# A change to a kernel

A Trainium2 kernel in raw Bass. Each change is traced through the code before it is run; then its result is given, and at the end why.

## The inputs

From the reference program:

~~~python
kernel_name = 'mk_audio_tower_d1_tok_audfeat768_r4_ad7947'
~~~

The reference program's inputs, by name, type and shape:

~~~text
x: float32 [32, 375, 192]
L0_tok_gamma: float32 [192]
L0_tok_beta: float32 [192]
L0_tok_w: float32 [192]
L0_tok_b: float32 [1]
L0_attn_w_qkv: float32 [192, 576]
L0_attn_b_qkv: float32 [576]
L0_attn_w_l: float32 [12, 12]
L0_attn_b_l: float32 [12]
L0_attn_w_w: float32 [12, 12]
L0_attn_b_w: float32 [12]
L0_attn_w_proj: float32 [192, 192]
L0_attn_b_proj: float32 [192]
L0_ffn_router_w: float32 [8, 192]
L0_ffn_Wg: float32 [8, 768, 192]
L0_ffn_Wu: float32 [8, 768, 192]
L0_ffn_Wd: float32 [8, 192, 768]
~~~

## The kernel

This version passes the check below. Parts that the changes do not touch are left out, as marked.

~~~python
import concourse.bass as bass
from concourse import mybir
from contextlib import ExitStack
F32 = mybir.dt.float32
F32R = mybir.dt.float32r
U32 = mybir.dt.uint32
I32 = mybir.dt.int32
ALU = mybir.AluOpType
ACT = mybir.ActivationFunctionType
AX = mybir.AxisListType
B, N, C = 32, 375, 192
KEEP = int(N * 0.7)
H, D = 12, 16
E, F = 8, 768
EPS = 1e-5
SCALE = D ** -0.5
TPP = 3
NP = N // TPP
XW = C + 2
X_RING = 3
AHEAD = 3
TILE = 88
SIZES = [TILE, TILE, KEEP - 2 * TILE]
CH = C // 2
QT = 10
ROWS = H * QT
RT = -(-KEEP // QT)
LAST = KEEP - QT * (RT - 1)
QP = RT * QT
P_RING = 6
Z_RING = 5
CA = 128
CB = C - CA
DUP = CA + 2 * CB
LAG_T = 4
SPLIT = (RT + 1) // 2
HALVES = ((0, SPLIT, 0, SPLIT * QT), (SPLIT, RT - SPLIT, SPLIT * QT, KEEP - SPLIT * QT))
# ... lines 38 to 46 left out
GW = GT * ROWS
BL_ROWS = (CB, CB + 32)
# ... lines 49 to 53 left out
def columns(table, name):
    names = list(table)
    at = sum(table[n] for n in names[:names.index(name)])
    return slice(at, at + table[name])
T = B * KEEP
REGION = -(-T // 128) * 128
TILES = (2 * T + E * 127) // 128
TILES += TILES % 2
SLOTS = -(-(E * REGION + (TILES + 2) * 128) // 128 ** 2) * 128 ** 2
PARTS = 3
PF = F // PARTS
BLANKS = SLOTS // 128 ** 2
PAIRS = TILES // 2 + 1
def build(nc, x, tok, early_w, late_w, WgT, WuT, WdT, out, xs, who, n_rows):
    outer = ExitStack()
    with outer:
# ... lines 70 to 78 left out
        ones = sb("ones", [128, 128])
        upper = sb("upper", [TILE, TILE])
        iota8 = sb("iota8", [TILE, 3, E])
        valid = sb("valid", [TILE, 3, E])
        run = sb("run", [TILE, E])
# ... lines 84 to 103 left out
        qh = alloc(att, "qh", [128, 4, RT * ROWS], F32R)
        kT = alloc(att, "kT", [128, 2 * 4 * KEEP], F32R)
# ... lines 106 to 111 left out
        prob = alloc(att, "prob", [128, P_RING, 3 * TILE])
        wz = alloc(att, "wz", [128, Z_RING, ROWS])
        hnT = alloc(att, "hnT", [128, 3, KEEP], F32R)
        hn = alloc(att, "hn", [TILE, 3, DUP])
        x_in = alloc(att, "x_in", [TILE, 3, XW])
# ... lines 117 to 147 left out
        idc = alloc(att, "idc", [TILE, 3], side="right")
# ... lines 149 to 153 left out
        hres = alloc(att, "hres", [TILE, 3, C], side="right")
        n2 = alloc(att, "n2", [TILE, 3, C], side="right")
# ... lines 156 to 161 left out
        lg = alloc(att, "lg", [TILE, 3, E], side="right")
# ... lines 163 to 173 left out
        slot_u = alloc(att, "slot_u", [TILE, 2, 3], U32, side="right")
        who_out = alloc(att, "who_out", [TILE, 2, 3, 2], U32, side="right")
# ... lines 176 to 193 left out
        dve_passed, pool_passed = sem("dve_passed"), sem("pool_passed")
        pool_c = sem("pool_c")
        consts_ready = sem("consts_ready")
        x_loaded = [sem(f"x_loaded{i}") for i in range(X_RING)]
        tok_loaded = sem("tok_loaded")
        dve_prep, dve_stat, dve_rank, pool_sel = sem("dve_prep"), sem("dve_stat"), sem("dve_rank"), sem("pool_sel")
# ... lines 200 to 203 left out
        prep_ready = sem("prep_ready")
        x_in_loaded = sem("x_in_loaded")
        x_res_loaded, x_res_ready = sem("x_res_loaded"), sem("x_res_ready")
        hn_ready, hnT_psum, hnT_ready = sem("hn_ready"), sem("hnT_psum"), sem("hnT_ready")
# ... lines 208 to 223 left out
        slots_ready, ids_sent = sem("slots_ready"), sem("ids_sent")
        blank_ready = sem("blank_ready")
        ids_zeroed = sem("ids_zeroed")
# ... lines 227 to 245 left out
        class Chain:
            def __init__(self, eng, signal, per):
                self.eng, self.sem, self.per, self.n, self.base = eng, signal, per, 0, 0
            def start(self, n):
                self.base, self.n = n * self.per, 0
            def mark(self, ins):
                self.n += 1
                ins.then_inc(self.sem, 1)
            def sync(self, apart=None):
                if apart is not None:
                    wait_apart(self.eng, self.sem, self.base + self.n, apart)
                else:
                    self.eng.wait_ge(self.sem, self.base + self.n)
            def link(self, ins):
                self.mark(ins)
                self.sync()
            def end(self):
                assert self.n == self.per, (self.n, self.per)
        def wait_apart(eng, signal, value, passed):
            eng.wait_ge(signal, value)
            eng.sem_inc(passed, 1)
        def wait(eng, signal, value):
            if not isinstance(value, int) or value > 0:
                eng.wait_ge(signal, value)
# ... lines 270 to 273 left out
        def batches_ahead(eng, body, between=None):
            for b in range(B):
                body(b, b % 2, b > 0, True, b < B - 1, b < B - 2)
            if between is not None:
                between()
            body(B, B % 2, True, False, False, False)
        def w_blocks(j):
            pairs = []
            for i in range(2):
                pairs.append((lambda w, c=i * DUP: w[:, c:c + CA], w_raw[:, j, i * C:i * C + CA]))
                pairs.append((lambda w, c=i * DUP + CA: w[:, c:c + 2 * CB].rearrange("p (a q) -> p a q", a=2),
                              w_raw[:, j, i * C + CA:i * C + C].unsqueeze(1).to_broadcast([128, 2, CB])))
            pairs.append((lambda w: w[:, 2 * DUP:2 * DUP + C], w_raw[:, j, 2 * C:3 * C]))
            return pairs
# ... lines 288 to 294 stand in the diff
        def lagging(b, r, lag, prev, this):
            if r >= lag:
                return [(b, r - lag)] if this else []
            return [(b - 1, r - lag + RT)] if prev else []
        SCORES, TURNED, VALUES = (0, 1, 5), (2, 3), 4
        def score_bank(r):
# ... lines 301 to 307 left out
        def halves(b, r, step, nxt, this, prev):
            own = [(b, g, j) for (g, j), at in HALF_SLOTS.items() if at[step] == r + RT and this and prev]
            own += [(b, g, j) for g, at in FIRST_HALVES.items() for j in range(2) if at[step] == r and this and not prev]
            return own + [(b + 1, g, j) for (g, j), at in HALF_SLOTS.items() if at[step] == r and nxt]
        def value_steps(b, r, prev, this):
            steps = [(bb, p, r - AV[p]) for bb, p, have in ((b, 0, this), (b - 1, 1, prev)) if have]
            return [(bb, p, s) for bb, p, s in steps if 0 <= s < QUADS]
        def values_over(b, r, prev, this):
            return [(bb, p) for bb, p, have in ((b, 0, this), (b - 1, 1, prev)) if have and r == VALUES_OUT[p]]
        @block.sync
        def _(sp):
            sp.sem_inc(h_stored, 32)
            sp.sem_inc(n_stored, 64)
            xv = x.rearrange("b (p t) c -> p b t c", t=TPP)
            def load_rows(s):
# ... lines 323 to 328 stand in the diff
            sp.dma_start(late[:], late_w).then_inc(w_loaded, 16)
            def load_x(b):
                sp.dma_start(x_in[:, 0:2, :], xs[bass.ds(b * N, 2 * TILE), :].rearrange("(t p) w -> p t w", p=TILE)).then_inc(x_in_loaded, 16)
                sp.dma_start(x_in[0:SIZES[2], 2, :], xs[bass.ds(b * N + 2 * TILE, SIZES[2]), :]).then_inc(x_in_loaded, 16)
            def load_res(b):
                sp.dma_start(x_res[:, 0:2, :], xs[bass.ds(b * N, 2 * TILE), 0:C].rearrange("(t p) w -> p t w", p=TILE)).then_inc(x_res_loaded, 16)
                sp.dma_start(x_res[0:SIZES[2], 2, :], xs[bass.ds(b * N + 2 * TILE, SIZES[2]), 0:C]).then_inc(x_res_loaded, 16)
            def store(b):
                sp.wait_ge(hres_ready, b + 1)
                sp.dma_start(out[bass.ds(b * KEEP, 2 * TILE), :].rearrange("(t p) w -> p t w", p=TILE), hres[:, 0:2, :]).then_inc(h_stored, 16)
                sp.dma_start(out[tok_rows(b, 2), :], hres[0:SIZES[2], 2, :]).then_inc(h_stored, 16)
                sp.wait_ge(n2_ready, b + 1)
                for c, src in ((slice(0, C), slice(0, C)), (slice(C, DUP), slice(CA, C))):
                    sp.dma_start(n_rows[bass.ds(b * KEEP, 2 * TILE), c].rearrange("(t p) w -> p t w", p=TILE), n2[:, 0:2, src]).then_inc(n_stored, 16)
                    sp.dma_start(n_rows[tok_rows(b, 2), c], n2[0:SIZES[2], 2, src]).then_inc(n_stored, 16)
            def chosen(s):
                sp.wait_ge(scattered[s % X_RING], 16 * TPP * (s // X_RING + 1))
# ... lines 346 to 349 left out
            sp.wait_ge(hn_ready, 1)
            load_x(1)
            load_rows(X_RING + 1)
            sp.wait_ge(blank_ready, 1)
            for k in range(BLANKS):
                sp.dma_start(who.rearrange("(k p n) o -> k p n o", p=128, n=128)[k], nobody[:]).then_inc(ids_zeroed, 16)
            sp.dma_start(n_rows[T:T + 128, :], blank[:]).then_inc(ids_zeroed, 16)
            sp.dma_start(out[T:T + 128, :], blank[:, 0:C]).then_inc(ids_zeroed, 16)
            def body(b, odd, prev, this, nxt, nxt2):
                if nxt2:
                    chosen(b + 2)
                    sp.wait_ge(hn_ready, b + 2)
# ... lines 362 to 368 left out
            def load_weights(experts):
                for e in experts:
                    for k in range(2):
                        src = (WgT, WuT)[k][:, e * 2 * F:(e + 1) * 2 * F].rearrange("p (j f) -> p j f", j=2)
                        sp.dma_start(raw3[k][:, 1:3, e, :], src).then_inc(raw_loaded[k][e], 16)
            def heads_over():
                sp.wait_ge(u_psum, 2 * QUADS * B)
                sp.wait_ge(ids_zeroed, 16 * (BLANKS + 2))
# ... lines 377 to 379 left out
            sp.dma_start(wd[:], WdT).then_inc(wd_loaded, 16)
            sp.wait_ge(att_over, 4)
            sp.wait_ge(n_stored, 64 * B + 64)
            sp.wait_ge(h_stored, 32 * B + 32)
            sp.wait_ge(tab_ready, 1)
            sp.wait_ge(ids_sent, 16 * 6 * B)
            def load_who(i, s, n):
                at = sp.value_load(tile_at[0:1, bass.ds(i, 1)], min_val=0, max_val=SLOTS - 128)
                if not isinstance(n, int):
                    sp.wait_ge(who_loaded[s], 16 * n)
                sp.dma_start(who_all[:, bass.ds(2 * i, 2)], who[bass.ds(at, 128), :]).then_inc(who_loaded[s], 16)
# ... lines 391 to 395 left out
            sp.wait_ge(added, 16 * TILES)
        @block.gpsimd
        def _(pool):
            ch = Chain(pool, pool_c, 0)
            ch.link(pool.memset(ident[:], 0.0))
            ch.link(pool.affine_select(out=ident[:], in_=ident[:], compare_op=ALU.not_equal, fill=1.0, base=0,
                                       pattern=[[-1, 128]], channel_multiplier=1))
            ch.link(pool.memset(half[:], -0.5))
            ch.link(pool.memset(earlier[:], 1.0))
            for t in range(TPP):
                ch.link(pool.affine_select(out=earlier[:, t, :].rearrange("p (a q) -> p a q", a=TPP),
                                           in_=earlier[:, t, :].rearrange("p (a q) -> p a q", a=TPP),
                                           compare_op=ALU.is_gt, fill=0.0, base=t,
                                           pattern=[[-1, TPP], [-TPP, NP]], channel_multiplier=TPP))
            ch.link(pool.iota(row0[:], pattern=[[N, B]], base=0, channel_multiplier=0,
                              allow_small_or_imprecise_dtypes=True))
            pool.sem_inc(consts_ready, 1)
            sel_c = Chain(pool, pool_sel, 8)
            def sel_score(s):
                c = sel_c
                c.start(s)
                rstd = xr[:, s % X_RING, :, C + 1]
                wait_apart(pool, dots_ready, s + 1, pool_passed)
                c.link(pool.tensor_scalar(sve[:], rstd, EPS, None, ALU.add))
                c.link(pool.tensor_tensor(sra[:], sve[:], half[0:NP, :], ALU.pow))
                c.link(pool.tensor_tensor(srb[:], sra[:], sra[:], ALU.mult))
                c.mark(pool.tensor_tensor(srb[:], srb[:], sve[:], ALU.mult))
                c.sync(pool_passed)
                c.link(pool.tensor_scalar(srb[:], srb[:], -0.5, 0.5, ALU.mult, ALU.add))
                c.link(pool.tensor_tensor(srb[:], srb[:], sra[:], ALU.mult))
                c.link(pool.tensor_tensor(rstd, srb[:], sra[:], ALU.add))
                c.mark(pool.tensor_tensor(score[:, s % X_RING], dots[:, s % X_RING], rstd, ALU.mult))
                c.sync(pool_passed)
                pool.tensor_scalar(score[:, s % X_RING], score[:, s % X_RING], c0[:, 0:1], None, ALU.add).then_inc(score_ready, 1)
                pool.wait_ge(score_ready, s + 1)
                c.end()
            def scatter(s):
                wait_apart(pool, place_ready, s + 1, pool_passed)
# ... lines 434 to 463 stand in the diff
                ch.link(pool.memset(blank[:], 0.0))
                pool.sem_inc(blank_ready, 1)
                ch.link(pool.iota(base8[:], pattern=[[REGION, E]], base=0, channel_multiplier=0,
                                  allow_small_or_imprecise_dtypes=True))
                ch.link(pool.iota(tix[:], pattern=[[1, 3]], base=-1, channel_multiplier=2,
                                  allow_small_or_imprecise_dtypes=True))
                for n in range(3):
                    ch.link(pool.memset(octal[:, n:n + 1], float(8 ** n)))
                ch.link(pool.memset(sign[0:CB, :], 1.0))
                ch.link(pool.memset(sign[CB:CA, :], -1.0))
                ch.link(pool.memset(kept[0:CB, :], 0.0))
                ch.link(pool.memset(kept[CB:CA, :], 1.0))
                ch.link(pool.memset(upto8[:], 1.0))
# ... lines 477 to 492 stand in the diff
                n = tiles_of(g)
                for j in range(2):
                    pool.tensor_tensor(q_full[:, g % 2, j, 0:n * ROWS].rearrange("p (r h q) -> p r h q", r=n, h=H),
                                       qs[:, j, GT * QT * g:GT * QT * g + QT * n].rearrange("p (r q) -> p r q", r=n).unsqueeze(2).to_broadcast([128, n, H, QT]),
                                       wl[:, j, :].unsqueeze(1).unsqueeze(3).to_broadcast([128, n, H, QT]),
                                       ALU.mult).then_inc(q_full_ready, 1)
                pool.wait_ge(q_full_ready, 2 * k + 2)
            def k_again(b, odd):
                wait_apart(pool, kT_hi, b + 1, pool_passed)
                par = odd * 4 * KEEP
                pool.tensor_copy(kT[0:CB, par + 3 * KEEP:par + 4 * KEEP], kT[0:CB, par + 2 * KEEP:par + 3 * KEEP]).then_inc(kT_again, 1)
# ... lines 504 to 511 left out
            def normalize(b):
                c = norm_c
                c.start(b)
                wait_apart(pool, ve_ready, b + 1, pool_passed)
                c.link(pool.tensor_scalar(ve[:], mv2[:, :, 1], EPS, None, ALU.add))
                c.link(pool.tensor_tensor(ra[:], ve[:], half[0:TILE, :], ALU.pow))
                c.link(pool.tensor_tensor(rb[:], ra[:], ra[:], ALU.mult))
                c.mark(pool.tensor_tensor(rb[:], rb[:], ve[:], ALU.mult))
                c.sync(pool_passed)
                c.link(pool.tensor_scalar(rb[:], rb[:], -0.5, 0.5, ALU.mult, ALU.add))
                c.link(pool.tensor_tensor(rb[:], rb[:], ra[:], ALU.mult))
                c.link(pool.tensor_tensor(rb[:], rb[:], ra[:], ALU.add))
                wait(pool, n2T_psum, b)
                wait_apart(pool, n_stored, 64 * b + 64, pool_passed)
                for t in range(3):
                    ins = pool.tensor_scalar(n2[:, t, :], hres[:, t, :], mv2[:, t, 0:1], rb[:, t:t + 1], ALU.subtract, ALU.mult)
# ... lines 528 to 577 stand in the diff
            def gather(i, s, n):
                pool.wait_ge(who_loaded[s], 16 * n + 16)
                wait(pool, xgT_psum, i - 1)
                pool.tensor_copy(from_row[:, s:s + 1], who_all[:, bass.ds(2 * i, 1)]).then_inc(index_ready, 1)
            def gather_go(i, s, n):
                pool.indirect_dma_start(out=xg[:, s, :], out_offset=None, in_=n_rows,
                                        in_offset=bass.IndirectOffsetOnAxis(ap=from_row[:, s:s + 1], axis=0)).then_inc(xg_loaded[s], 16)
            def add(i, s):
                wait(pool, added, 16 * i)
                pool.tensor_copy(to_row[:, s:s + 1], who_all[:, bass.ds(2 * i, 1)]).then_inc(index_ready, 1)
            def add_go(i, s):
                pool.indirect_dma_start(out=out, out_offset=bass.IndirectOffsetOnAxis(ap=to_row[:, s:s + 1], axis=0),
                                        in_=yo[:, s, :], in_offset=None, compute_op=ALU.add).then_inc(added, 16)
            def step(i, s, n):
                gather(i, s, n)
                wait_apart(pool, index_ready, 2 * i - 2, pool_passed)
# ... lines 594 to 596 left out
                wait_apart(pool, y_ready, i - 2, pool_passed)
                add_go(i - 3, 1 - s)
            for i in range(3):
                gather(i, i % 2, i // 2)
                wait_apart(pool, index_ready, i + 1, pool_passed)
# ... lines 602 to 606 left out
            for i in range(TILES - 3, TILES):
                add(i, i % 2)
                pool.wait_ge(index_ready, TILES + i + 1)
                wait_apart(pool, y_ready, i + 1, pool_passed)
                add_go(i, i % 2)
        @block.scalar
        def _(act):
            def wide(s):
                act.wait_ge(score_ready, s + 1)
                wait(act, rows_ready, s)
                nc.scalar.activation(sc_wide[:], score[:, s % X_RING].unsqueeze(2).to_broadcast([NP, TPP, NP]), ACT.Copy).then_inc(wide_ready, 1)
            def hnT_out(b):
                act.wait_ge(hnT_psum, b + 1)
                for j in range(2):
                    ins = nc.scalar.activation(hnT[:, 2 * j, :], bank[6 + j][:, 0:KEEP], ACT.Copy)
                ins.then_inc(hnT_hi, 1)
            def q_out(b):
                act.wait_ge(q_psum, b + 1)
                wait(act, q_full_ready, 2 * NG * b)
                for j in range(2):
                    ins = nc.scalar.activation(qs[:, j, 0:KEEP], bank[6 + j][:, 0:KEEP], ACT.Identity, bias=bqk[:, j:j + 1], scale=SCALE)
                ins.then_inc(qs_ready, 1)
            def k_out(b, odd):
                act.wait_ge(k_psum, b + 1)
                for j in range(2):
                    ins = nc.scalar.activation(kT[:, odd * 4 * KEEP + 2 * j * KEEP:odd * 4 * KEEP + (2 * j + 1) * KEEP], bank[6 + j][:, 0:KEEP],
                                               ACT.Identity, bias=bqk[:, 2 + j:3 + j])
                ins.then_inc(kT_hi, 1)
# ... lines 635 to 639 left out
            def q_hi(b, g, j):
# ... lines 641 to 643 left out
                wait(act, s_psum, (b - 1) * RT + GT * g + tiles_of(g))
                nc.scalar.activation(qh[:, 2 * j, g * GW:g * GW + n], q_full[:, g % 2, j, 0:n], ACT.Copy).then_inc(qh_hi, 1)
            def exp_out(b, r):
                act.wait_ge(max_done, b * RT + r + 1)
                wait(act, t_psum, b * RT + r - P_RING + 1)
                nc.scalar.activation(prob[0:ROWS, (b * RT + r) % P_RING, 0:KEEP], score_bank(r)[0:ROWS, 0:KEEP], ACT.Exp,
                                     bias=nmax[0:ROWS, r:r + 1], accum_out=zsum[0:ROWS, r:r + 1]).then_inc(exp_done, 1)
            def mix_scaled(b, r):
                act.wait_ge(rz_ready, b * RT + r + 1)
                wait(act, t_psum, b * RT + r - Z_RING + 1)
                nc.scalar.activation(wz[:, (b * RT + r) % Z_RING, :], mix, ACT.Copy, scale=rz[:, r:r + 1]).then_inc(wz_ready, 1)
            def p_out(b, r):
                n, half = queries_of(r), half_of(r)
                act.wait_ge(t_psum, b * RT + r + 1)
                if r == HALVES[half][0]:
                    wait(act, u_psum, QUADS * (2 * (b - 1) + half + 1))
# ... lines 660 to 665 left out
            def body(b, odd, prev, this, nxt, between={}):
                for r in range(RT):
# ... lines 668 to 685 left out
                    for bb, q in lagging(b, r, 1, prev, this):
                        mix_scaled(bb, q)
                    for bb, g, j in halves(b, r, 0, nxt, this, prev):
                        q_hi(bb, g, j)
            wide(0)
            act.wait_ge(w_loaded, 32)
            act.wait_ge(bq_ready, 1)
            for j in range(2):
                for dst, src in w_blocks(j):
                    ins = nc.scalar.activation(dst(wq[:, 2 * j]), src, ACT.Copy)
            ins.then_inc(w_hi_ready, 1)
# ... lines 697 to 709 stand in the diff
                for e in experts:
                    for k in range(2):
                        act.wait_ge(raw_loaded[k][e], 16)
                        nc.scalar.activation(w3[k][:, 0, e, :], raw3[k][:, 1, e, :], ACT.Copy).then_inc(first_hi, 1)
                        wait(act, rest_split, 2 * e + k - 1)
                        nc.scalar.activation(hh[:, k, :].bitcast(F32R), raw3[k][:, 2, e, :], ACT.Copy, scale=sign[:, 0:1]).then_inc(rest_hi, 1)
            batches(act, body, {N2T: lambda: round_weights((0, 1)), ROUTE + 3: lambda: round_weights((2,))})
            act.wait_ge(ed_ready, B)
            act.sem_inc(att_over, 1)
# ... lines 719 to 721 left out
            def x_hi_out(i, s):
                act.wait_ge(xgT_psum, i + 1)
                wait(act, gu_psum, PARTS * (i - 1))
                nc.scalar.activation(x_hi[:, s], bank[6][:, 0:256].rearrange("p (j q) -> p j q", j=2), ACT.Copy).then_inc(x_hi_ready, 1)
            def gate(i, k):
                act.wait_ge(gu_psum, PARTS * i + k + 1)
                wait(act, hh_ready, PARTS * (i - 1) + k + 1)
                nc.scalar.activation(sg[:, k * PF:(k + 1) * PF], bank[k][:, 0:PF], ACT.Silu).then_inc(silu_done, 1)
            def hT_out(i):
                act.wait_ge(hT_psum, i + 1)
                wait(act, y_psum, i)
# ... lines 733 to 753 left out
        def _(pe):
            pe.wait_ge(consts_ready, 1)
# ... lines 756 to 760 left out
            def hnT_in(b):
                pe.wait_ge(hn_ready, b + 1)
                wait(pe, pos_used, b - 1)
# ... lines 764 to 767 left out
                ins.then_inc(hnT_psum, 1)
            HN_PRODUCTS = ((0, 0), (0, 1), (1, 0), (2, 2), (3, 2))
            def qk_in(b, which, signal):
                for c in range(2):
                    at = which * DUP + c * CA
# ... lines 773 to 784 left out
            def scores(b, r, odd):
# ... lines 786 to 789 left out
                wait(pe, exp_done, b * RT + r - 2)
# ... lines 791 to 795 left out
            def mix_turn(b, r):
                n = queries_of(r)
                pe.wait_ge(wz_ready, b * RT + r + 1)
                wait(pe, p_ready, b * RT + r - 1)
# ... lines 800 to 804 left out
            def av(b, p, s, odd):
                first, count, at, n = HALVES[p]
                pe.wait_ge(v_ready, b + 1)
                pe.wait_ge(p_ready, b * RT + first + count)
                if s == 0:
                    wait(pe, oT_ready, 2 * b + p)
# ... lines 811 to 838 left out
            def pos_in(b):
                pe.wait_ge(oh_ready, b + 1)
                pe.matmul(bank[7][0:TILE, 0:3 * E], upper[:], ohs[:].rearrange("p t e -> p (t e)"), start=True, stop=True)
                pe.matmul(bank[7][0:TILE, 3 * E:6 * E], ones[0:TILE, 0:TILE], ohs[:].rearrange("p t e -> p (t e)"), start=True, stop=True).then_inc(pos_psum, 1)
            def body(b, odd, prev, this, nxt, between={}):
                for r in range(RT):
# ... lines 845 to 850 left out
                    if b + AHEAD < B and r == TURN:
                        wait(pe, oT_ready, 2 * b)
                        turn_scores(b + AHEAD, VALUES)
                    if b + AHEAD < B and r == AV[0]:
                        pe.wait_ge(place_ready, b + AHEAD + 1)
# ... lines 856 to 865 left out
                    if prev and r == PROJ:
# ... lines 867 to 869 left out
                    if nxt and r == VV:
                        if prev:
                            pe.wait_ge(hres_ready, b)
                        else:
                            pe.wait_ge(kT_ready, b + 2)
                        v_in(b + 1)
                    if prev and r == N2T:
                        if nxt:
                            pe.wait_ge(v_ready, b + 2)
                        n2T_in(b - 1)
# ... lines 880 to 885 stand in the diff
            pe.wait_ge(prep_ready, 2)
            pe.wait_ge(w_loaded, 32)
            hnT_in(0)
            pe.wait_ge(w_lo_ready, 1)
            pe.wait_ge(hnT_ready, 1)
            qk_in(0, 0, q_psum)
# ... lines 892 to 897 left out
            pe.wait_ge(place_ready, AHEAD)
            batches(pe, body)
            pe.wait_ge(pos_psum, B)
            pe.sem_inc(att_over, 1)
# ... lines 902 to 910 left out
            def x_turn(i, s, n):
                pe.wait_ge(xg_loaded[s], 16 * n + 16)
                wait(pe, x_lo_ready, i)
# ... lines 914 to 916 left out
            def gate_up(i, s, k, at):
                pe.wait_ge(x_lo_ready, i + 1)
                wait(pe, hh_ready, PARTS * (i - 1) + k + 1)
# ... lines 920 to 925 left out
            def h_turn(i, s):
                pe.wait_ge(hh_ready, PARTS * i + PARTS)
                wait(pe, hT_ready, i)
# ... lines 929 to 931 left out
            def down(i, at):
                pe.wait_ge(hT_ready, i + 1)
                wait(pe, y_ready, i)
# ... lines 935 to 941 left out
            def pair(n, first, last):
                at = experts(n)
                for s in range(2):
# ... lines 945 to 948 left out
                    gate_up(i, s, 1, at[s])
                    if not (last and s == 1):
                        x_turn(i + 1, 1 - s, n + s)
                    gate_up(i, s, 2, at[s])
                    if not (first and s == 0):
                        down(i - 1, at[s - 1])
            x_turn(0, 0, 0)
            pair(0, True, False)
            with pe.Fori(1, TILES // 2 - 1) as n:
                pair(n, False, False)
            pair(TILES // 2 - 1, False, True)
            h_turn(TILES - 1, 1)
            down(TILES - 1, experts(TILES // 2)[-1])
# ... lines 962 to 979 stand in the diff
            ch.link(dve.tensor_tensor(c0[:], c1[:], tok_b, ALU.add))
            ch.link(dve.tensor_tensor(gw[:], gamma, tok_w, ALU.mult))
            stat_c = Chain(dve, dve_stat, 3 * TPP - 1)
            rank_c = Chain(dve, dve_rank, 2 * TPP)
            def row_stats(s):
                stat_c.start(s)
                dve.wait_ge(x_loaded[s % X_RING], 16 * (s // X_RING + 1))
                for t in range(TPP):
                    stat_c.mark(dve.bn_stats(stats[:, t, :], xr[:, s % X_RING, t, 0:C]))
            def row_means(s):
                stat_c.sync(dve_passed)
                for t in range(TPP):
                    stat_c.mark(dve.bn_aggr(xr[:, s % X_RING, t, C:XW], stats[:, t, :]))
            def row_dots(s):
                stat_c.sync()
                wait(dve, dots_ready, s)
# ... lines 996 to 1002 left out
            def count_above(s, t, at):
                if t == 0:
                    rank_c.start(s)
                    wait(dve, place_ready, s)
                    dve.wait_ge(rows_ready, s + 1)
                rank_c.sync()
                rank_c.mark(dve.tensor_scalar(junk[:, 0, :], bank[at][0:NP, 0:N], score[:, s % X_RING, t:t + 1], 0.0, ALU.is_gt, ALU.add,
                                              accum_out=above[:, t:t + 1]))
            def count_equal(s, t, at):
                rank_c.mark(dve.scalar_tensor_tensor(out=junk[:, 1, :], in0=bank[at][0:NP, 0:N], scalar=score[:, s % X_RING, t:t + 1],
                                                     in1=earlier[:, t, :], op0=ALU.is_equal, op1=ALU.mult, accum_out=equal[:, t:t + 1]))
            def find_place(s):
                rank_c.sync(dve_passed)
# ... lines 1016 to 1021 stand in the diff
                dve.tensor_tensor(hnT[CB:CA, 2, :], bank[7][CB:CA, 0:KEEP], hnT[CB:CA, 2, :].bitcast(F32), ALU.subtract).then_inc(hnT_ready, 1)
            def q_lo(b, g, j):
                k = b * NG + g
                n = tiles_of(g) * ROWS
                rows, at = (slice(0, CA), slice(0, CB))[j], slice(g * GW, g * GW + n)
                dve.wait_ge(qh_hi, 2 * k + j + 1)
                dve.tensor_tensor(qh[rows, 2 * j + 1, at], q_full[rows, g % 2, j, 0:n], qh[rows, 2 * j, at].bitcast(F32),
                                  ALU.subtract).then_inc(qh_lo, 1)
            def k_lo(b, odd):
                dve.wait_ge(kT_hi, b + 1)
                par = odd * 4 * KEEP
                for j, rows, to, hi in ((0, slice(0, CA), 1, 0), (1, slice(CB, CA), 2, 2)):
                    ins = dve.scalar_tensor_tensor(out=kT[rows, par + to * KEEP:par + (to + 1) * KEEP], in0=bank[6 + j][rows, 0:KEEP],
                                                   scalar=bqk[rows, 2 + j:3 + j],
                                                   in1=kT[rows, par + hi * KEEP:par + (hi + 1) * KEEP].bitcast(F32),
                                                   op0=ALU.add, op1=ALU.subtract)
                ins.then_inc(kT_ready, 1)
            def v_out(b, odd):
                dve.wait_ge(v_psum, b + 1)
                wait(dve, u_psum, 2 * QUADS * (b - 1))
                for t in range(3):
                    n = SIZES[t]
                    ins = dve.tensor_tensor(vp[0:n, odd, t, :, 0:D], bank[6 + t // 2][0:n, (t % 2) * C:(t % 2) * C + C].rearrange("p (h d) -> p h d", h=H),
                                            bv[0:n, :].rearrange("p (h d) -> p h d", h=H), ALU.add)
                ins.then_inc(v_ready, 1)
            def row_max(b, r):
                dve.wait_ge(s_psum, b * RT + r + 1)
                dve.tensor_reduce(nmax[0:ROWS, r:r + 1], score_bank(r)[0:ROWS, 0:KEEP], AX.X, ALU.max, negate=True).then_inc(max_done, 1)
# ... lines 1050 to 1052 left out
            def oT_out(b, p):
                first, count, at, n = HALVES[p]
                dve.wait_ge(u_psum, QUADS * (2 * b + p + 1))
                wait(dve, proj_psum, b)
                dve.tensor_copy(oT[:, :, at:at + n], bank[VALUES][:, 0:QUADS * n].rearrange("p (k q) -> p k q", k=QUADS)).then_inc(oT_ready, 1)
# ... lines 1058 to 1070 left out
            def norm_out(b):
# ... lines 1072 to 1079 left out
                dve.sem_inc(ve_ready, 1)
# ... lines 1081 to 1090 left out
            def route_rank(b):
# ... lines 1092 to 1096 left out
                dve.sem_inc(dl_ready, 1)
                c.mark(dve.tensor_copy(ixf[:], ix[:, :, 0:2]))
            def route_hot(b):
# ... lines 1100 to 1106 left out
                dve.sem_inc(oh_ready, 1)
            def route_weights(b):
# ... lines 1109 to 1111 left out
                wait(dve, ids_sent, 16 * 6 * b)
# ... lines 1113 to 1116 left out
            def slot_out(b):
# ... lines 1118 to 1124 left out
                dve.sem_inc(pos_used, 1)
            def slot_pick(b):
# ... lines 1127 to 1131 left out
                dve.tensor_scalar(idc[:], idc[:], float(KEEP), None, ALU.add).then_inc(slots_ready, 1)
                c.end()
            def body(b, odd, prev, this, nxt, between={}):
                for r in range(RT):
# ... lines 1136 to 1143 left out
                    if nxt and r == HNT + 1:
                        hnT_lo(b + 1)
                    if b + AHEAD < B and r == STATS:
                        row_stats(b + AHEAD)
                    if b + AHEAD < B and r == MEANS:
                        row_means(b + AHEAD)
                    if b + AHEAD < B and r == DOTS:
                        row_dots(b + AHEAD)
                    if b + AHEAD < B and 0 <= r - RANK < 2 * TPP:
                        (count_above, count_equal)[(r - RANK) % 2](b + AHEAD, (r - RANK) // 2, VALUES)
                    if b + AHEAD < B and r == RANK + 2 * TPP - 1:
                        find_place(b + AHEAD)
                    if nxt and r == KK + 1:
                        k_lo(b + 1, 1 - odd)
# ... lines 1158 to 1168 stand in the diff
                        route_rank(b - 1)
                    if prev and r == ROUTE + 3:
                        route_hot(b - 1)
                    if prev and r == ROUTE + 5:
                        route_weights(b - 1)
                    if prev and r == POS + 1:
                        slot_out(b - 1)
                    if prev and r == POS + 2:
                        slot_pick(b - 1)
            def choose(s):
                for t in range(TPP):
# ... lines 1180 to 1191 stand in the diff
            for j in range(2):
# ... lines 1193 to 1209 stand in the diff
                for e in experts:
                    for k in range(2):
                        dve.wait_ge(first_hi, 2 * e + k + 1)
                        dve.tensor_tensor(w3[k][:, 1, e, :], raw3[k][:, 1, e, :], raw3[k][:, 0, e, :], ALU.subtract).then_inc(first_split, 1)
                        dve.wait_ge(rest_hi, 2 * e + k + 1)
                        dve.scalar_tensor_tensor(out=w3[k][:, 2, e, :], in0=raw3[k][:, 2, e, :], scalar=kept[:, 0:1], in1=hh[:, k, :],
                                                 op0=ALU.mult, op1=ALU.add).then_inc(rest_split, 1)
# ... lines 1217 to 1223 stand in the diff
            L(dve.tensor_scalar(cnti[:], cnt[:], 127.0, None, ALU.add))
            L(dve.tensor_scalar(cnti[:], cnti[:], 7, None, ALU.logical_shift_right))
            L(dve.tensor_copy(cntf[:], cnti[:]))
            L(dve.tensor_scalar(jump[:], cntf[:], -128.0, float(REGION), ALU.mult, ALU.add))
            L(dve.tensor_tensor(sums[:], upto8[:], cntf[0:PAIRS, :].unsqueeze(1).to_broadcast([PAIRS, E, E]), ALU.mult))
            L(dve.tensor_reduce(upto[:], sums[:], AX.X, ALU.add))
# ... lines 1230 to 1232 left out
            L(dve.tensor_tensor(te[:], te[:], octal[:], ALU.mult))
            L(dve.tensor_reduce(cols[:, 0:1], te[:], AX.X, ALU.add))
            L(dve.tensor_tensor(ge[:], ge[:], jump[0:PAIRS, :].unsqueeze(1).to_broadcast([PAIRS, 3, E]), ALU.mult))
            L(dve.tensor_reduce(ta[:], ge[:], AX.X, ALU.add))
            L(dve.scalar_tensor_tensor(out=cols[:, 1:3], in0=tix[:, 1:3], scalar=128.0, in1=ta[:, 1:3], op0=ALU.mult, op1=ALU.add))
            dve.sem_inc(tab_cols, 1)
# ... lines 1239 to 1245 left out
            def x_lo_out(i, s):
                dve.wait_ge(x_hi_ready, i + 1)
                dve.tensor_tensor(x_lo[:, s], bank[6][:, 0:256].rearrange("p (j q) -> p j q", j=2), x_hi[:, s].bitcast(F32),
                                  ALU.subtract).then_inc(x_lo_ready, 1)
            def mult(i, s, k):
                dve.wait_ge(silu_done, PARTS * i + k + 1)
                wait(dve, hT_psum, i - 1)
                dve.tensor_tensor(hh[:, s, k * PF:(k + 1) * PF], sg[:, k * PF:(k + 1) * PF], bank[k][:, PF:2 * PF], ALU.mult).then_inc(hh_ready, 1)
            def y_out(i, s, n):
                dve.wait_ge(y_psum, i + 1)
                dve.wait_ge(who_loaded[s], 16 * n + 16)
                wait(dve, added, 16 * i - 16)
                dve.tensor_scalar(yo[:, s, :], bank[7][:, 0:C], who_all[:, bass.ds(2 * i + 1, 1)].bitcast(F32), None, ALU.mult).then_inc(y_ready, 1)
# ... lines 1259 to 1275 left out
def kernel(x, L0_tok_gamma, L0_tok_beta, L0_tok_w, L0_tok_b, L0_attn_w_qkv, L0_attn_b_qkv, L0_attn_w_l,
# ... lines 1277 to 1311 left out
    ins = [nc.dram_tensor(name, a.shape, mybir.dt.from_np(a.dtype), kind="ExternalInput").ap() for name, a in arrays.items()]
    out = nc.dram_tensor("out", (T + 128, C), F32, kind="ExternalOutput").ap()
    xs = nc.dram_tensor("xs", (B * N, XW), F32, kind="Internal").ap()
    who = nc.dram_tensor("who", (SLOTS, 2), U32, kind="Internal").ap()
# ... lines 1316 to 1319 left out
~~~

## The check

Each version is built for the chip and then run in the instruction-level simulator with its race detector on. The run must end, and the outputs must be finite and agree with the reference within bounds. A version can fail by a data race, a semaphore race, a deadlock, NaN or inf, wrong values, a read of memory that it has not written, or a refusal by the build. The simulator fills memory that was never written with NaN and refuses most reads of bytes that still belong to an earlier tile.

## Change 1, to the kernel above

~~~diff
--- before.py
+++ after.py
@@ -288,7 +288,7 @@
         def tok_rows(b, t):
             return bass.ds(b * KEEP + TILE * t, SIZES[t])
         PROJ, N2T, ROUTE, POS = 9, 17, 19, 24
-        HN, HNT, QQ, KK, VV = 0, 1, 3, 5, 11
+        HN, HNT, QQ, KK, VV = 19, 1, 3, 5, 11
         AV = (19, 5)
         VALUES_OUT = (23, 8)
         STATS, MEANS, DOTS, WIDE, TURN, RANK = 3, 4, 5, 9, 12, 13
@@ -323,6 +323,7 @@
                 sp.dma_start(xr[:, s % X_RING, :, 0:C], xv[:, s]).then_inc(x_loaded[s % X_RING], 16)
             load_rows(0)
             sp.dma_start(tokp[:], tok).then_inc(tok_loaded, 16)
+            sp.wait_ge(x_loaded[0], 16)
             load_rows(1)
             sp.dma_start(early[:], early_w).then_inc(w_loaded, 16)
             load_rows(2)
@@ -434,30 +435,31 @@
                 for t in range(TPP):
                     pool.indirect_dma_start(out=xs, out_offset=bass.IndirectOffsetOnAxis(ap=place[:, s % X_RING, t:t + 1], axis=0),
                                             in_=xr[:, s % X_RING, t, :], in_offset=None).then_inc(scattered[s % X_RING], 16)
-            for s in range(AHEAD):
-                sel_score(s)
-            scatter(0)
+            sel_score(0)
             ch.link(pool.memset(qs[:], 0.0))
             ch.link(pool.memset(zsum[:], 1.0))
             ch.link(pool.memset(rz[:], 1.0))
-            ch.link(pool.memset(hres[:], 0.0))
-            ch.link(pool.memset(n2[:], 0.0))
-            ch.link(pool.memset(lg[:], 0.0))
+            scatter(0)
+            pool.sem_inc(prep_ready, 1)
+            for s in range(1, AHEAD):
+                sel_score(s)
             scatter(1)
-            ch.link(pool.memset(ones[:], 1.0))
-            ch.link(pool.affine_select(out=upper[:], in_=ones[0:TILE, 0:TILE], compare_op=ALU.is_gt, fill=0.0,
-                                       base=0, pattern=[[1, TILE]], channel_multiplier=-1))
-            ch.link(pool.iota(iota8[:], pattern=[[0, 3], [1, E]], base=0, channel_multiplier=0,
-                              allow_small_or_imprecise_dtypes=True))
-            ch.link(pool.memset(valid[:], 1.0))
-            ch.link(pool.affine_select(out=valid[:], in_=valid[:], compare_op=ALU.is_gt, fill=0.0, base=KEEP,
-                                       pattern=[[-TILE, 3], [0, E]], channel_multiplier=-1))
-            ch.link(pool.iota(run[:], pattern=[[REGION, E]], base=0, channel_multiplier=0,
-                              allow_small_or_imprecise_dtypes=True))
-            ch.link(pool.iota(idc[:], pattern=[[TILE, 3]], base=0, channel_multiplier=1,
-                              allow_small_or_imprecise_dtypes=True))
-            pool.sem_inc(prep_ready, 1)
-            scatter(2)
+            def route_consts():
+                ch.link(pool.memset(hres[:], 0.0))
+                ch.link(pool.memset(n2[:], 0.0))
+                ch.link(pool.memset(lg[:], 0.0))
+                ch.link(pool.memset(ones[:], 1.0))
+                ch.link(pool.affine_select(out=upper[:], in_=ones[0:TILE, 0:TILE], compare_op=ALU.is_gt, fill=0.0,
+                                           base=0, pattern=[[1, TILE]], channel_multiplier=-1))
+                ch.link(pool.iota(iota8[:], pattern=[[0, 3], [1, E]], base=0, channel_multiplier=0,
+                                  allow_small_or_imprecise_dtypes=True))
+                ch.link(pool.memset(valid[:], 1.0))
+                ch.link(pool.affine_select(out=valid[:], in_=valid[:], compare_op=ALU.is_gt, fill=0.0, base=KEEP,
+                                           pattern=[[-TILE, 3], [0, E]], channel_multiplier=-1))
+                ch.link(pool.iota(run[:], pattern=[[REGION, E]], base=0, channel_multiplier=0,
+                                  allow_small_or_imprecise_dtypes=True))
+                ch.link(pool.iota(idc[:], pattern=[[TILE, 3]], base=0, channel_multiplier=1,
+                                  allow_small_or_imprecise_dtypes=True))
             def later_consts():
                 ch.link(pool.iota(nobody[:, :, 0], pattern=[[1, 128]], base=T, channel_multiplier=0))
                 ch.link(pool.memset(nobody[:, :, 1], 0))
@@ -477,16 +479,6 @@
                 ch.link(pool.affine_select(out=upto8[:], in_=upto8[:], compare_op=ALU.is_ge, fill=0.0, base=0,
                                            pattern=[[1, E], [-1, E]], channel_multiplier=0))
                 pool.sem_inc(consts_ready, 1)
-            def hn_make(b):
-                wait(pool, hnT_psum, b)
-                wait_apart(pool, x_in_loaded, 32 * b + 32, pool_passed)
-                for t in range(3):
-                    n = SIZES[t]
-                    for to, of in ((slice(0, C), slice(0, C)), (slice(C, DUP), slice(CA, C))):
-                        ins = pool.tensor_scalar(hn[0:n, t, to], x_in[0:n, t, of], x_in[0:n, t, C:C + 1], x_in[0:n, t, C + 1:C + 2],
-                                                 ALU.subtract, ALU.mult)
-                ins.then_inc(hn_ready, 1)
-                pool.wait_ge(hn_ready, b + 1)
             def q_scaled(b, g):
                 k = b * NG + g
                 wait(pool, qh_lo, 2 * (k - 1))
@@ -528,50 +520,54 @@
                 ins.then_inc(n2_ready, 1)
                 pool.wait_ge(n2_ready, b + 1)
                 c.end()
-            def send_ids(b):
+            def send_ids(b, first, count):
                 wait_apart(pool, slots_ready, b + 1, pool_passed)
-                for t in range(3):
+                for i in range(first, first + count):
+                    t, k = i // 2, i % 2
                     n = SIZES[t]
-                    for k in range(2):
-                        pool.indirect_dma_start(out=who, out_offset=bass.IndirectOffsetOnAxis(ap=slot_u[0:n, k, t:t + 1], axis=0),
-                                                in_=who_out[0:n, k, t, :], in_offset=None).then_inc(ids_sent, 16)
+                    pool.indirect_dma_start(out=who, out_offset=bass.IndirectOffsetOnAxis(ap=slot_u[0:n, k, t:t + 1], axis=0),
+                                            in_=who_out[0:n, k, t, :], in_offset=None).then_inc(ids_sent, 16)
             norm_c = Chain(pool, pool_norm, 7)
             def body(b, odd, prev, this, nxt, nxt2):
+                sent = b >= 2
+                if sent:
+                    send_ids(b - 2, 0, 3)
                 if nxt:
                     pool.wait_ge(qs_ready, b + 2)
                     q_scaled(b + 1, 0)
                     k_again(b + 1, 1 - odd)
                 if b + AHEAD < B:
                     sel_score(b + AHEAD)
+                if sent:
+                    send_ids(b - 2, 3, 2)
                 if nxt:
                     q_scaled(b + 1, 1)
+                if sent:
+                    send_ids(b - 2, 5, 1)
                 if prev:
                     normalize(b - 1)
                 if nxt:
                     q_scaled(b + 1, 2)
                 if this:
                     residual(b)
-                if nxt2:
-                    hn_make(b + 2)
                 if b + AHEAD < B:
                     scatter(b + AHEAD)
                 if nxt:
                     q_scaled(b + 1, 3)
-                if prev:
-                    if b == 1:
-                        pool.wait_ge(ids_zeroed, 16 * (BLANKS + 2))
-                    send_ids(b - 1)
-            hn_make(0)
+                if b == 1:
+                    pool.wait_ge(ids_zeroed, 16 * (BLANKS + 2))
             pool.wait_ge(w_loaded, 32)
             pool.wait_ge(qs_ready, 1)
             q_scaled(0, 0)
             k_again(0, 0)
             q_scaled(0, 1)
-            hn_make(1)
+            scatter(2)
             for g in range(2, NG):
                 q_scaled(0, g)
+            route_consts()
             later_consts()
             batches_ahead(pool, body)
+            send_ids(B - 1, 0, 6)
             pool.wait_ge(ids_sent, 16 * 6 * B)
             pool.sem_inc(att_over, 1)
             pool.wait_ge(att_over, 4)
@@ -697,13 +693,13 @@
             for s in range(1, AHEAD):
                 wide(s)
             act.wait_ge(prep_ready, 2)
-            hnT_out(0)
-            q_out(0)
-            k_out(0, 0)
             for row in BL_ROWS:
                 ins = nc.scalar.activation(qh[row:row + 1, 3, :].rearrange("p (r h q) -> p r h q", r=RT, h=H),
                                            blr[row:row + 1, :].unsqueeze(1).unsqueeze(3).to_broadcast([1, RT, H, QT]), ACT.Copy)
             ins.then_inc(bl_hi, 1)
+            hnT_out(0)
+            q_out(0)
+            k_out(0, 0)
             for j in range(2):
                 q_hi(0, 0, j)
             def round_weights(experts):
@@ -880,6 +876,8 @@
                     if prev and r == ROUTE:
                         route_in(b - 1)
                     if prev and r == POS:
+                        if b == 1:
+                            pe.wait_ge(consts_ready, 2)
                         pos_in(b - 1)
             for s in range(AHEAD):
                 turn_scores(s, (*TURNED, VALUES)[s])
@@ -962,18 +960,9 @@
         @block.vector
         def _(dve):
             dve.sem_inc(pos_used, 1)
+            ch = Chain(dve, dve_prep, 0)
             dve.memset(vp[:], 0.0)
-            dve.memset(prob[:], 0.0)
-            dve.memset(qh[CB:CA, 3, :].bitcast(F32), 0.0)
-            ch = Chain(dve, dve_prep, 0)
-            ch.mark(dve.memset(kT[CB:CA, :].bitcast(F32), 0.0))
-            ch.sync()
-            dve.memset(prob[96:128, :, 0:KEEP], 1.0)
-            for parity in range(2):
-                at = (4 * parity + 3) * KEEP
-                for row in BL_ROWS:
-                    ins = dve.memset(kT[row:row + 1, at:at + KEEP].bitcast(F32), 1.0)
-            ins.then_inc(prep_ready, 1)
+            ch.mark(dve.memset(prob[:], 0.0))
             gamma, beta, tok_w, tok_b = (tokp[:, columns(TOK, n)] for n in TOK)
             dve.wait_ge(tok_loaded, 16)
             ch.link(dve.scalar_tensor_tensor(out=junk[:, 0, 0:C], in0=beta, scalar=1.0, in1=tok_w, op0=ALU.mult, op1=ALU.mult, accum_out=c1[:]))
@@ -1016,6 +1005,15 @@
                 rank_c.end()
                 dve.scalar_tensor_tensor(out=place[:, s % X_RING], in0=above[:], scalar=row0[:, s:s + 1], in1=equal[:],
                                          op0=ALU.add, op1=ALU.add).then_inc(place_ready, 1)
+            def hn_make(b):
+                wait(dve, hnT_psum, b)
+                dve.wait_ge(x_in_loaded, 32 * b + 32)
+                for t in range(3):
+                    n = SIZES[t]
+                    for to, of in ((slice(0, C), slice(0, C)), (slice(C, DUP), slice(CA, C))):
+                        ins = dve.tensor_scalar(hn[0:n, t, to], x_in[0:n, t, of], x_in[0:n, t, C:C + 1], x_in[0:n, t, C + 1:C + 2],
+                                                ALU.subtract, ALU.mult)
+                ins.then_inc(hn_ready, 1)
             def hnT_lo(b):
                 dve.wait_ge(hnT_hi, b + 1)
                 dve.tensor_tensor(hnT[:, 1, :], bank[6][:, 0:KEEP], hnT[:, 0, :].bitcast(F32), ALU.subtract)
@@ -1158,11 +1156,15 @@
                     for bb, g, j in halves(b, r, 1, nxt, this, prev):
                         q_lo(bb, g, j)
                     if prev and r == PROJ + 1:
+                        if b == 1:
+                            dve.wait_ge(consts_ready, 2)
                         hres_out(b - 1)
                     if prev and r == PROJ + 2:
                         norm_out(b - 1)
                     if nxt and r == VV + 1:
                         v_out(b + 1, 1 - odd)
+                    if b + 2 < B and r == HN:
+                        hn_make(b + 2)
                     if prev and r == ROUTE + 1:
                         route_out(b - 1)
                     if prev and r == ROUTE + 2:
@@ -1180,12 +1182,25 @@
                     count_above(s, t, (*TURNED, VALUES)[s])
                     count_equal(s, t, (*TURNED, VALUES)[s])
                 find_place(s)
-            for s in range(AHEAD):
+            def first_rows(s):
                 row_stats(s)
                 row_means(s)
                 row_dots(s)
+            first_rows(0)
+            dve.memset(qh[CB:CA, 3, :].bitcast(F32), 0.0)
+            ch.mark(dve.memset(kT[CB:CA, :].bitcast(F32), 0.0))
+            ch.sync()
             dve.wait_ge(consts_ready, 1)
             choose(0)
+            dve.memset(prob[96:128, :, 0:KEEP], 1.0)
+            for parity in range(2):
+                at = (4 * parity + 3) * KEEP
+                for row in BL_ROWS:
+                    ins = dve.memset(kT[row:row + 1, at:at + KEEP].bitcast(F32), 1.0)
+            ins.then_inc(prep_ready, 1)
+            for s in range(1, AHEAD):
+                first_rows(s)
+            choose(1)
             dve.wait_ge(w_loaded, 32)
             dve.tensor_scalar(bqk[:, 0:2], bqk[:, 0:2], SCALE, None, ALU.mult).then_inc(bq_ready, 1)
             dve.wait_ge(w_hi_ready, 1)
@@ -1193,17 +1208,17 @@
                 for dst, src in w_blocks(j):
                     ins = dve.tensor_tensor(dst(wq[:, 2 * j + 1]), src, dst(wq[:, 2 * j]).bitcast(F32), ALU.subtract)
             ins.then_inc(w_lo_ready, 1)
-            for s in range(1, AHEAD):
-                choose(s)
-            dve.wait_ge(prep_ready, 2)
-            hnT_lo(0)
-            k_lo(0, 0)
-            v_out(0, 0)
+            hn_make(0)
+            choose(2)
             dve.wait_ge(bl_hi, 1)
             low = BL_ROWS[1]
             dve.tensor_tensor(qh[low:low + 1, 3, :].rearrange("p (r h q) -> p r h q", r=RT, h=H),
                               blr[low:low + 1, :].unsqueeze(1).unsqueeze(3).to_broadcast([1, RT, H, QT]),
                               qh[low:low + 1, 3, :].bitcast(F32).rearrange("p (r h q) -> p r h q", r=RT, h=H), ALU.subtract).then_inc(bl_ready, 1)
+            hnT_lo(0)
+            hn_make(1)
+            k_lo(0, 0)
+            v_out(0, 0)
             for j in range(2):
                 q_lo(0, 0, j)
             def split(experts):
@@ -1217,7 +1232,6 @@
             batches(dve, body, {PROJ + 3: lambda: split((0, 1))})
             dve.wait_ge(slots_ready, B)
             dve.sem_inc(att_over, 1)
-            dve.wait_ge(consts_ready, 2)
             tb_c = Chain(dve, dve_tab, 0)
             L = tb_c.link
             L(dve.tensor_tensor(cnt[:], run[:], base8[:], ALU.subtract))
~~~

### Trace

1. Hunks in order.
   - HN goes from 0 to 19.
   - SP gains `wait_ge(x_loaded[0], 16)` before `load_rows(1)`.
   - Pool prologue: `sel_score(0)`, three memsets (qs, zsum, rz), `scatter(0)`, prep_ready, then `sel_score(1..2)` and `scatter(1)`. The hres/n2/lg/ones/upper/iota8/valid/run/idc set moves into `route_consts`.
   - `hn_make` leaves Pool for DVE.
   - `send_ids` is split 3/2/1 and runs one body later. `scatter(2)` comes after `q_scaled(0, 1)`.
   - ACT: bl_hi copies move before `hnT_out(0)`.
   - PE waits consts_ready 2 before the first `pos_in`.
   - DVE: the prob, qh, kT memsets are spread out. `first_rows(0)`, `choose(0)`, then `first_rows(1..2)` and `choose(1)` come before bq_ready. `hn_make(0)` and `choose(2)` come after w_lo_ready. `hn_make(1)` sits between `hnT_lo(0)` and `k_lo(0, 0)`. Consts waits move into body 1.

2. SP wait. `load_rows(0)` adds 16 to x_loaded[0]. The next user of that ring slot is row set 3. The value 16 is reached by one DMA only, and the full 16 is what the Trainium skill's page on DMA ("DMA: Bandwidth & Descriptors") requires for landed data. It depends on no compute engine. Closed.

3. Early DVE memsets. `ch.mark(dve.memset(prob[:], 0.0))` makes n=1. The following `ch.link` waits include it. The kT memset is marked and `ch.sync()` follows before the row memsets of 1.0 into kT and before prob[96:128]. Does any write to prob overlap unordered? The wait at the sync counts the prob memset too. Closed.

4. Pool prologue. `sel_score(0)` waits dots_ready 1, from `first_rows(0)`. `scatter(0)` waits place_ready 1, from `choose(0)`. prep_ready reaches 2 from Pool once and DVE once, and ACT's `wait_ge(prep_ready, 2)` and PE's are its users. DVE's own increment comes after `choose(0)`. Does `choose(0)` need anything behind prep_ready? It needs rows_ready 1. ACT's `wide(0)` runs first on ACT, waiting score_ready 1 only, and PE runs `turn_scores(s)` for s in 0..2 before its own prep_ready wait. No cycle for s=0.

5. `choose(1)` on DVE. New order: `first_rows(1)`, `first_rows(2)`, `choose(1)`, then `dve.wait_ge(w_loaded, 32)` and the tensor_scalar on bqk with `.then_inc(bq_ready, 1)`. The first thing in `choose(1)` is `count_above(1, 0, ...)`, where t == 0 gives `dve.wait_ge(rows_ready, 2)`. Who brings rows_ready to 2? The body of `turn_scores` is left out, but `wide(s)` shows the hand-over: ACT waits `wait(act, rows_ready, s)` before it overwrites the single `sc_wide`, then signals wide_ready. So rows_ready s+1 marks that PE has turned the sc_wide of set s. Set 1's rows need `wide(1)`.

6. When does ACT issue `wide(1)`? Its printed order is: `wide(0)`, `act.wait_ge(w_loaded, 32)`, `act.wait_ge(bq_ready, 1)`, the wq copies with w_hi_ready, and only then `for s in range(1, AHEAD): wide(s)`. The ACT hunk leaves that loop in place; only the bl_hi copies move, further down. So ACT stands at bq_ready = 0.

7. Is there another source for bq_ready? The only printed increment is the DVE one. In the old order DVE ran `choose(0)`, then bq_ready, w_hi_ready, w_lo_ready, and only then `choose(1)`; that gave ACT its signal before DVE asked for rows_ready 2. In the new order DVE waits rows_ready 2 (value 1), PE cannot turn set 1 (wide_ready 1), ACT waits bq_ready 1 (value 0), and bq_ready is behind DVE's wait. This is a cycle of DVE, PE and ACT. It does not depend on timing: each engine's stream is in order.

8. Could something else free it? Pool: `sel_score(1)` and `sel_score(2)` complete, since dots_ready reaches 3 before `choose(1)`. Then `scatter(1)` waits place_ready 2, which is behind `choose(1)`. SP can progress as far as `chosen(0)` and the x loads, whatever the omitted lines hold, and then `wait_ge(hn_ready, 1)`; `hn_make(0)` is also behind DVE's block. Every engine ends up waiting. w_loaded 32 does arrive, but it is not the missing signal.

9. Anything that fails before this point? `first_rows(1)` writes stats and possibly junk after `choose(0)`. `find_place(0)` has `rank_c.sync(dve_passed)`, so the counts that use junk are done. qs, zsum, rz memsets are linked and precede prep_ready, whose readers never pass. The moved memsets of qh and kT precede any consumer, as those need prep_ready 2. No race is seen here.

10. The rest, briefly. `hn_make(0)` on DVE reads x_in after x_in_loaded 32, and writes hn before hn_ready 1: sound. `send_ids`: DVE's `route_weights(b-1)` waits ids_sent 96(b-1), and Pool in body b sends set b-2, making 96(b-1); b=32 waits 2976 and gets sets 0..30. The last set is sent after the bodies, before `wait_ge(ids_sent, 16 * 6 * B)`. The ids_zeroed wait ends body 1, ahead of the first send in body 2. hres/lg writers wait for consts_ready 2 in body 1, after `route_consts`. These hold, but the run does not reach them.

11. Weighing. One fault is found, certain on every schedule: DVE's `choose(1)` before bq_ready, against ACT's `wait_ge(bq_ready, 1)` before `wide(1)`. The one unseen link is the PE wait on wide_ready inside `turn_scores`, and the reuse guard in `wide` implies it. The forecast is a stop in the prologue, with DVE on rows_ready, PE on wide_ready and ACT on bq_ready.

Verdict before the run: it deadlocks (chance of passing: 3 in 100).

### Result

The version deadlocked.

~~~text
DeadlockException: Deadlock detected!
simulate(): machine quiescent with 27 timeline(s) still parked — deadlock:
  core 0 I-12831: parked on SemWait { wait: SyncWait { sync_type: semaphore, id: 114, ant_name: Some("wide_ready"), wait_mode: sem_ge_imm, wait_value: Some(2), wait_reg: None }, receive_overhead_ns: 29 }
  core 0 I-29569: parked on SemWait { wait: SyncWait { sync_type: semaphore, id: 115, ant_name: Some("rows_ready"), wait_mode: sem_ge_imm, wait_value: Some(2), wait_reg: None }, receive_overhead_ns: 11 }
  core 0 I-4318: parked on SemWait { wait: SyncWait { sync_type: semaphore, id: 136, ant_name: Some("bq_ready"), wait_mode: sem_ge_imm, wait_value: Some(1), wait_reg: None }, receive_overhead_ns: 8 }
[cut]
~~~

## Trying a fix

Steps 5 to 7 found this fault. The message shows `wide_ready` awaited at 2 (PE), `rows_ready` at 2 (DVE) and `bq_ready` at 1 (ACT); the rest is cut. Issuing `wide(1)` before ACT's `bq_ready` wait supplies the missing link and keeps the early `choose(1)`.

~~~diff
--- before.py
+++ after.py
@@ -685,4 +685,5 @@
                         q_hi(bb, g, j)
             wide(0)
+            wide(1)
             act.wait_ge(w_loaded, 32)
             act.wait_ge(bq_ready, 1)
@@ -691,5 +692,5 @@
                     ins = nc.scalar.activation(dst(wq[:, 2 * j]), src, ACT.Copy)
             ins.then_inc(w_hi_ready, 1)
-            for s in range(1, AHEAD):
+            for s in range(2, AHEAD):
                 wide(s)
             act.wait_ge(prep_ready, 2)
~~~

`wide(1)` needs `score_ready` 2, fed by `first_rows(1)` ahead of `choose(1)`, and `rows_ready` 1 from PE; neither needs `bq_ready`. `wide(2)` stays before `choose(2)` can need it, and `rows_ready` still guards `sc_wide`. Each set is widened once, so counts are unchanged. The remaining risk is a second fault behind the stop, in left-out SP or DVE lines around `hn_make` and the moved constants. Chance of passing: 80 in 100.

The patched version passed the check.

The run confirms that the ring is gone and that the prologue and the lines behind it agree with the reference in the simulator; the patched version was not run on a chip. The patch cures the fault and keeps the early `choose(1)`. ACT's `wq` copies follow the score of set 1, but the early `choose(1)` already asks for that: `bq_ready` stands behind it, and it needs `wide(1)`. Raising `bq_ready` on DVE before `choose(1)` would be another place to mend.

## Why change 1 failed

The rule comes from the code: a signal that a wait needs, directly or through other engines, must not stand behind that wait in its own engine's stream.

Before the change, DVE issued the `bqk` instruction between `choose(0)` and the later `choose(s)`, which protected these lines.

A chip would be harmed too. No timing satisfies the ring, and the Trainium skill's page "Debugging Trainium Hangs" lists an unsatisfiable set of semaphore waits as a cause of kernel hangs. The chip case is not run.

The trace in hindsight. The forecast was right. Steps 5 to 7 decided it, and they hold.

The PE wait on `wide_ready` lay in left-out lines, and step 5 inferred it from the reuse guard in `wide`. The message settles it. Step 8 says more than the printed code supports when it has SP reach `wait_ge(hn_ready, 1)` whatever the left-out lines hold. A `chosen(1)` among those lines would stop SP earlier, because `scatter(1)` waits for `place_ready` 2. In either case SP cannot free the ring, and the printed part of the message does not show where SP stood. The failing run never reached the later points of step 10, such as the 96(b-1) count of `ids_sent`. The patched version keeps those lines and passed the simulator.

To carry over. When a prologue is reordered and a block with a cross-engine wait moves ahead of a semaphore increment on the same engine, follow that wait through the other engines' streams and check that none of them first waits for the increment now behind it.
